# A change to a kernel

A Trainium2 kernel in raw Bass. Each change is traced through the code before it is run; then its result is given, and at the end why.

## The inputs

From the reference program:

~~~python
kernel_name = 'mk_seq_postln_d1_jaxref_r4_21fde0'
_drawn_inputs = setup_inputs
def setup_inputs(seed: int=0):
    np.random.seed(seed)
    _w = jnp.asarray
    def _L0_attn_setup():
        import jax, jax.numpy as jnp
        import numpy as np
        D_MODEL = 512
        NUM_HEADS = 16
        HEAD_DIM = D_MODEL // NUM_HEADS
        def _rotary(x, head_dim):
            T = x.shape[-2]
            pos = jnp.arange(T, dtype=jnp.float32)[:, None]
            dim = jnp.arange(head_dim // 2, dtype=jnp.float32)[None, :]
            angle = pos * (1.0 / jnp.power(10000.0, 2.0 * dim / head_dim))
            cos = jnp.cos(angle)
            sin = jnp.sin(angle)
            x1 = x[..., :head_dim // 2]
            x2 = x[..., head_dim // 2:]
            return jnp.concatenate([x1 * cos - x2 * sin, x2 * cos + x1 * sin], axis=-1)
        key = jax.random.key(seed)
        ks = jax.random.split(key, 9)
        B, T, D, H, HD = (2, 512, D_MODEL, NUM_HEADS, HEAD_DIM)
        s = 1.0 / np.sqrt(D)
        return {'x': jax.random.normal(ks[0], (B, T, D), jnp.float32), 'Wq': jax.random.normal(ks[1], (D, D), jnp.float32) * s, 'bq': jnp.zeros((D,), jnp.float32), 'Wk': jax.random.normal(ks[2], (D, HD), jnp.float32) * s, 'bk': jnp.zeros((HD,), jnp.float32), 'Wv': jax.random.normal(ks[3], (D, HD), jnp.float32) * s, 'bv': jnp.zeros((HD,), jnp.float32), 'Wo': jax.random.normal(ks[4], (D, D), jnp.float32) * s, 'bo': jnp.zeros((D,), jnp.float32)}
    _L0_attn_in = _L0_attn_setup()
    def _L0_ffn_setup():
        import jax, jax.numpy as jnp
        import numpy as np
        EPS = 1e-08
        def _quantize(w):
            gamma = jnp.mean(jnp.abs(w))
            return jnp.clip(jnp.round(w / (gamma + EPS)), -1.0, 1.0)
        def _bitlinear(x, w):
            return jnp.matmul(x, _quantize(w).T)
        key = jax.random.key(seed)
        k1, k2, k3, k4 = jax.random.split(key, 4)
        d, h = (512, 1408)
        x = jax.random.normal(k1, (4, 512, d), dtype=jnp.float32)
        w1 = jax.random.normal(k2, (h, d), dtype=jnp.float32)
        w2 = jax.random.normal(k3, (h, d), dtype=jnp.float32)
        w3 = jax.random.normal(k4, (d, h), dtype=jnp.float32)
        return {'x': x, 'w1': w1, 'w2': w2, 'w3': w3}
    _L0_ffn_in = _L0_ffn_setup()
    _d = {'L0_attn_x': _L0_attn_in['x'], 'L0_attn_Wq': _L0_attn_in['Wq'], 'L0_attn_bq': _L0_attn_in['bq'], 'L0_attn_Wk': _L0_attn_in['Wk'], 'L0_attn_bk': _L0_attn_in['bk'], 'L0_attn_Wv': _L0_attn_in['Wv'], 'L0_attn_bv': _L0_attn_in['bv'], 'L0_attn_Wo': _L0_attn_in['Wo'], 'L0_attn_bo': _L0_attn_in['bo'], 'L0_ffn_w1': _L0_ffn_in['w1'], 'L0_ffn_w2': _L0_ffn_in['w2'], 'L0_ffn_w3': _L0_ffn_in['w3']}
    _x0 = _d['L0_attn_x']
    _d['L0_attn_x'] = jax.random.normal(jax.random.fold_in(jax.random.key(seed), 1), (4, 512, 512), dtype=_x0.dtype)
    del _x0
    return _d
def setup_inputs(seed=0):
    import zlib
    import numpy as np
    out = dict(_drawn_inputs(seed))
    spreads = {'L0_attn_bq': (0.0, 0.553),
     'L0_attn_bk': (0.0, 0.764),
     'L0_attn_bv': (0.0, 0.1),
     'L0_attn_bo': (0.0, 0.1)}
    factors = {}
    for name, (base, spread) in spreads.items():
        noise = np.random.default_rng([zlib.crc32(name.encode()), seed]).standard_normal(out[name].shape)
        drawn = base * np.exp(spread * noise) if base else spread * noise
        out[name] = jnp.asarray(drawn.astype(out[name].dtype))
    for name, factor in factors.items():
        out[name] = (out[name] * factor).astype(out[name].dtype)
    return out
~~~

## The kernel

This version passes the check below. Parts that the changes do not touch are left out, as marked.

~~~python
from contextlib import ExitStack
import numpy as np
import concourse.bass as bass
from concourse import mybir
# ... lines 5 to 10 stand in the diff
P = 128
B, T, D, H, F = 4, 512, 512, 16, 1408
HD = D // H
DT = D // P
TT = T // P
HG = H * HD // P
HPG = H // HG
FT = F // P
SCALE = float(HD) ** -0.5
# ... lines 20 to 24 left out
QR = 2
SUMS = 4
PIECES = 4
SR = 3
UNITS = ["q0", "k", "q1", "q2", "q3"]
BESIDE = (["up0", "up1", "up2", "up3", "q2", "up4", "up5", "up6", "q3"]
          + [f"up{f}" for f in range(7, FT)] + ["dn0", "dn1", "dn2", "dn3"])
FIRST_Q_AT = [3, 7]
DOWN_FIRST = 4
DOWN_CUT = 7
ABS_AT = [0, 0, 1, 1, 2, 3, 4, 5, 9, 9, 10, 10]
# ... lines 36 to 41 stand in the diff
    return isinstance(period, int) and period == B
def is_last(period):
    return isinstance(period, int) and period == B - 1
def norm_count(c, ln, t):
    n = (c * 2 + ln) * TT + t
    if isinstance(c, int) and (c, ln, t) == (B - 2, 1, TT - 1):
        n += TT
    elif isinstance(c, int) and (c, ln) == (B - 1, 0):
        n -= 1
    return n + 1
def late_bank(period, use):
    return "a" if use in ("wo0", "wo2", "wo3") else "b"
def bank_uses(bank, period):
# ... lines 55 to 60 stand in the diff
        uses += [use for use in [f"{stage}{t}" for stage in ("wo", "ht") for t in range(TT)]
                 if late_bank(period, use) == bank]
    if not last and bank == "a":
        uses += ["q1"]
    for h in range(H + 1):
        use = BESIDE[h]
        if use[:1] == "q" and bank == "a" and not last:
            uses.append(use)
        elif use[:2] == "up" and not first:
            uses.append(use)
        elif use[:2] == "dn" and not first and (int(use[2:]) % 2 == 0) == (bank == "a"):
# ... lines 72 to 82 stand in the diff
        def sb(name, shape, dt=F32):
            return ctx.enter_context(nc.sbuf_tensor(name, shape, dt))
        def sem(name):
            return ctx.enter_context(nc.semaphore(name))
        wq_sb = sb("wq_sb", [P, DT, D])
        wo_sb = sb("wo_sb", [P, HG, D])
        small_sb = sb("small_sb", [P, 2 * DT * HD + HG + 1])
        q1 = sb("q1", [P, DT * F], F16)
        q2 = sb("q2", [P, DT * F], F16)
        q3 = sb("q3", [P, FT * D], F16)
        b_sb = sb("b_sb", [P, HD + D])
        table_sb = sb("table_sb", [P, 2 * T + 2 * P])
        xT_sb = sb("xT_sb", [P, DT, T])
        late = sb("late", [P, FT * T + 3 * DT * T])
# ... lines 97 to 106 stand in the diff
        sh_sb = sb("sh_sb", [P, 2 * SR])
        sums = sb("sums", [P, H, TT])
        rc = sb("rc", [P, H, TT])
        rexp = sb("rexp", [P, TT, HPG, HD])
        rT = sb("rT", [P, T])
        cx = sb("cx", [P, HG, T])
        stat = sb("stat", [P, 2, TT, 6])
        mv = sb("mv", [P, 2, TT, 2])
        rstd = sb("rstd", [P, 2, TT])
        nhalf = sb("nhalf", [P, 1])
        asum = sb("asum", [P, 3, SUMS])
        atot = sb("atot", [P, 3])
        ones = sb("ones", [P, P])
# ... lines 120 to 124 left out
        wk_sb = small_sb[:, 0:DT * HD].rearrange("p (k d) -> p k d", k=DT)
        wv_sb = small_sb[:, DT * HD:2 * DT * HD].rearrange("p (k d) -> p k d", k=DT)
        bias = small_sb[:, 2 * DT * HD:]
# ... lines 128 to 136 left out
        def bank(name):
# ... lines 138 to 141 left out
        a_ps = bank("a_ps")
        b_ps = bank("b_ps")
        wq0_in = sem("wq0_in")
        wq_in = sem("wq_in")
        small_in = sem("small_in")
# ... lines 147 to 152 left out
        ones_set = sem("ones_set")
# ... lines 154 to 159 left out
        bias_scaled = sem("bias_scaled")
        xT_in = [sem(f"xT_in{n}") for n in range(2)]
        x_in = sem("x_in")
        bo_added = sem("bo_added")
        a_filled = sem("a_filled")
        a_drained = sem("a_drained")
        b_filled = sem("b_filled")
        b_drained = sem("b_drained")
# ... lines 168 to 173 left out
        hi_done = sem("hi_done")
        lo_done = sem("lo_done")
        k_ready = sem("k_ready")
        q_in = [sem(f"q_in{j}") for j in range(HPG)]
        scored = sem("scored")
        maxed = sem("maxed")
        expd = sem("expd")
# ... lines 181 to 192 left out
        h_hi = sem("h_hi")
        h_lo = sem("h_lo")
        gated = sem("gated")
# ... lines 196 to 201 stand in the diff
        def stand(engine):
            engine.sem_inc(stood, 1)
        def ain(b, use):
            return at_use("a", b, use)
        def bin_(b, use):
            return at_use("b", b, use)
        def wide(n):
            return (a_ps, a_filled, a_drained, ain) if n % 2 == 0 else (b_ps, b_filled, b_drained, bin_)
        def late_tile(b, use):
            if is_tail(b):
                ps = (s_ps + t_ps + [c_ps] + s_ps)[TAIL.index(use)]
                return ps, tail_filled, tail_drained, lambda b, use: TAIL.index(use) + 1
            return wide(0) if late_bank(b, use) == "a" else wide(1)
        def score_ring(b):
            return SR + 1 if isinstance(b, int) and b == 0 else SR
        def score_bank(b, n):
# ... lines 218 to 223 stand in the diff
        @block.sync
        def _(sp):
            def stack(b, g):
                sp.wait_ge(hi_done, b * len(UNITS) + UNITS.index(f"q{g}") + 1)
                for j in range(HPG):
                    for r in (0, 2, 1, 3):
# ... lines 230 to 237 stand in the diff
                    sp.dma_start(xT_sb[:, :, :].rearrange("p k t -> p (k t)")[:, cols],
                                 xT[b, :, cols]).then_inc(xT_in[half], 16)
            def store(c, t):
                sp.wait_ge(normed, norm_count(c, 1, t))
                stand(sp)
                sp.dma_start(out[c, t * P:(t + 1) * P, :], h_sb[:, t, :]).then_inc(h_free, 16)
            def period(b):
                first, last = isinstance(b, int) and b == 0, isinstance(b, int) and b == B - 1
                if first:
                    sp.wait_ge(xT_in[1], 16)
                    sp.dma_start(wq_sb[:, :, P:], wq[:, P:].rearrange("(k p) n -> p k n", p=P)).then_inc(wq_in, 16)
                    sp.dma_start(stage[0][:, 0:DT * F // 2], w1[:, 0:DT * F // 2]).then_inc(w_ffn[0], 16)
                stack(b, 0)
                if first:
                    sp.dma_start(stage[0][:, DT * F // 2:], w1[:, DT * F // 2:]).then_inc(w1_rest, 16)
                    sp.dma_start(stage[1], w2).then_inc(w_ffn[1], 16)
                stack(b, 1)
                if first:
                    sp.dma_start(wo_sb[:, :, :], wo.rearrange("(k p) n -> p k n", p=P)).then_inc(wo_in, 16)
                if not first:
                    sp.wait_ge(normed, (b * 2 - 1) * TT)
                    stand(sp)
                    sp.dma_start(xb, x[b, :, :].rearrange("(t p) d -> p t d", p=P)).then_inc(x_in, 16)
                sp.wait_ge(scored, (b * H + HPG) * TT)
                stand(sp)
                stack(b, 2)
                if first:
                    sp.wait_ge(rounded, PIECES)
                    sp.dma_start(stage[2], w3).then_inc(w_ffn[2], 16)
                sp.wait_ge(scored, (b * H + 2 * HPG) * TT)
                stand(sp)
                stack(b, 3)
                if first:
                    sp.wait_ge(rounded, 2 * PIECES)
# ... lines 272 to 277 stand in the diff
                if not first:
                    for t in range(TT):
                        store(b - 1, t)
            load_xT(0)
            period(0)
            with sp.Fori(1, B - 1) as b:
                period(b)
            period(B - 1)
            for t in range(TT):
                store(B - 1, t)
            sp.wait_ge(h_free, (B + 1) * TT * 16)
        @block.gpsimd
        def _(pool):
            pool.memset(ones[:, :], 1.0).then_inc(ones_set, 1)
            pool.memset(nhalf[:, :], -0.5).then_inc(nhalf_set, 1)
            pool.wait_ge(nhalf_set, 1)
            def cosines(b, name):
                u = UNITS.index(name)
                if name == "k":
                    pool.wait_ge(b_drained, bin_(b, "k"))
                else:
                    pool.wait_ge(a_drained, ain(b, name))
                pool.wait_ge(rotated, b * len(UNITS) + u)
                pool.tensor_tensor(rot[:, 0, :], raw[:, u % 2, :], cos_sb, ALU.mult).then_inc(cos_done, 1)
                if isinstance(b, int) and b == 0 and name in POOL_ROTATES:
                    n = b * len(UNITS) + u
                    pool.wait_ge(swapped, n + 1)
                    pool.tensor_tensor(rot[:, 1, :], rot[:, 1, :], sin_sb, ALU.mult).then_inc(sin_done, 1)
                    pool.wait_ge(sin_done, n + 1)
                    pool.wait_ge(cos_done, n + 1)
                    pool.tensor_tensor(rot[:, 1, :], rot[:, 0, :], rot[:, 1, :], ALU.add).then_inc(rotated, 1)
            def round_weight(n, c):
                w, q = piece(stage[n], c, PIECES), piece((q1, q2, q3)[n], c, PIECES)
                steps = 2 * (n * PIECES + c)
                pool.tensor_scalar(w, w, thr[:, n, 0:1], ROUND, ALU.mult, ALU.add).then_inc(pool_step, 1)
# ... lines 313 to 315 left out
                pool.tensor_scalar(q, w, 1.0, -ROUND, ALU.mult, ALU.add).then_inc(rounded, 1)
            def inverse_std(c, ln, t):
# ... lines 318 to 320 left out
                pool.tensor_scalar(rstd[:, ln, t:t + 1], mv[:, ln, t, 1:2], LN_EPS, None,
                                   ALU.add).then_inc(eps_added, 1)
# ... lines 323 to 325 left out
            def period(b):
                first = isinstance(b, int) and b == 0
                cosines(b, "q0")
                cosines(b, "k")
                if not first:
                    for t in range(TT):
                        inverse_std(b - 1, 0, t)
                cosines(b, "q1")
                cosines(b, "q2")
                if first:
                    pool.wait_ge(thr_step, 2)
                    for c in range(PIECES):
                        round_weight(0, c)
                cosines(b, "q3")
                if first:
                    pool.wait_ge(thr_step, 2 * 2)
                    for c in range(PIECES):
                        round_weight(1, c)
                    pool.wait_ge(thr_step, 2 * 3)
                    for c in range(PIECES):
                        round_weight(2, c)
                pool.wait_ge(x_in, (b + 1) * 16)
                for t in range(TT):
                    pool.tensor_tensor(xb[:, t, :], xb[:, t, :], bo_sb, ALU.add).then_inc(bo_added, 1)
                if not first:
                    for t in range(TT - 1 if is_last(b) else TT):
                        inverse_std(b - 1, 1, t)
# ... lines 353 to 364 left out
        def _(act):
            act.dma_start(wq_sb[:, :, 0:P], wq[:, 0:P].rearrange("(k p) n -> p k n", p=P)).then_inc(wq0_in, 16)
            act.dma_start(small_sb[:, :], small).then_inc(small_in, 16)
            act.dma_start(table_sb[:, :], table).then_inc(table_in, 16)
            act.dma_start(b_sb[:, :], b_rows.partition_broadcast(P)).then_inc(b_in, 16)
            def unit(b, name):
# ... lines 371 to 374 left out
                if name == "k":
                    act.wait_ge(b_filled, bin_(b, name))
                    act.activation(raw[:, u % 2, :], b_ps[:, :], ACT.Identity,
                                   bias=bias[:, HG:HG + 1]).then_inc(b_drained, 1)
                else:
                    g = int(name[1:])
                    act.wait_ge(a_filled, ain(b, name))
                    act.activation(raw[:, u % 2, :], a_ps[:, :], ACT.Identity, bias=bias[:, g:g + 1],
                                   scale=-SCALE).then_inc(a_drained, 1)
            def h_high(b, t):
                ps, filled, drained, at = late_tile(b, f"ht{t}")
                act.wait_ge(filled, at(b, f"ht{t}"))
                act.activation(hT[:, 0, :, t * P:(t + 1) * P], ps[:, :].rearrange("p (k t) -> p k t", k=DT),
                               ACT.Copy, scale=H_SCALE).then_inc(h_hi, 1)
            def tanh(b, f):
                act.wait_ge(a_filled, ain(b, f"up{f}"))
                if f and is_tail(b):
                    act.wait_ge(b_drained, bin_(b, f"up{f - 1}"))
                elif f:
                    act.wait_ge(gated, (b - 1) * FT + f)
                act.activation(th[:, :], a_ps[:, :], ACT.Tanh, scale=0.5 / H_SCALE).then_inc(a_drained, 1)
            def g_high(b, f):
                if is_tail(b):
                    act.wait_ge(b_drained, bin_(b, f"up{f}"))
# ... lines 399 to 402 left out
                act.activation(gT[:, 0, f, :], gated_tile(b, f), ACT.Copy).then_inc(g_hi, 1)
            def exps(b, h, t):
                n = h * TT + t
# ... lines 406 to 413 stand in the diff
                if h >= PTR:
                    act.wait_ge(ctx_filled, b * HG + (h - PTR) // HPG + 1)
                act.activation(pt_sb[:, h % PTR, k, :], t_ps[k % 2][:, :], ACT.Copy).then_inc(pt_act, 1)
            def abs_sum(i):
# ... lines 418 to 422 left out
                act.activation(piece((q1, q2, q3)[n], c, SUMS), piece(stage[n], c, SUMS), ACT.Abs,
                               accum_out=asum[:, n, c:c + 1]).then_inc(abs_summed, 1)
            def norm_row(b, g):
                act.wait_ge(a_filled, ain(b, f"r{g}"))
                act.wait_ge(ctx_done, b * HG + g)
                act.activation(rT[:, :], a_ps[:, :], ACT.Copy).then_inc(a_drained, 1)
# ... lines 429 to 449 left out
            def heads(b):
                owed = ""
                for h in range(H + 1):
# ... lines 453 to 467 left out
                        exps(b, h, 3)
                    if h % HPG == 0 and 0 < h < H:
                        norm_row(b, h // HPG - 1)
                    if h >= 1:
                        move(b, h - 1, 2)
            def period(b):
                first = isinstance(b, int)
                unit(b, "q0")
                act.wait_ge(kv_filled, 3 * b + 1)
                act.activation(th[:, :], c_ps[:, :], ACT.Copy).then_inc(kv_drained, 1)
                unit(b, "k")
                act.wait_ge(kv_filled, 3 * b + 2)
                act.activation(vp_sb, c_ps[:, :], ACT.Copy).then_inc(kv_drained, 1)
                if not first:
                    h_high(b, 0)
                    h_high(b, 1)
                    h_high(b, 2)
                    exps(b, 0, 0)
                    exps(b, 0, 1)
                    h_high(b, 3)
                unit(b, "q1")
                if not first:
                    exps(b, 0, 2)
                (first_heads if first else heads)(b)
                norm_row(b, HG - 1)
            act.wait_ge(small_in, 16)
            act.activation(bias[:, 0:HG], bias[:, 0:HG], ACT.Copy, scale=-SCALE).then_inc(bias_scaled, 1)
            act.wait_ge(bias_scaled, 1)
            period(0)
            with act.Fori(1, B) as b:
                period(b)
            for t in range(TT):
                h_high(B, t)
            for f in range(FT):
                tanh(B, f)
                g_high(B, f)
        @block.vector
        def _(dve):
            def thresholds(n):
                dve.wait_ge(abs_total, n + 1)
                dve.tensor_reduce(atot[:, n:n + 1], c_ps[:, 0:SUMS], AX.X, ALU.add).then_inc(total_read, 1)
                dve.wait_ge(total_read, n + 1)
                dve.tensor_scalar(thr[:, n, 1:2], atot[:, n:n + 1], 1.0 / (D * F), Q_EPS, ALU.mult,
# ... lines 511 to 516 stand in the diff
                if name == "k":
                    dve.wait_ge(b_drained, bin_(b, "k"))
                else:
                    dve.wait_ge(a_drained, ain(b, name))
                dve.wait_ge(lo_done, n)
                stand(dve)
                dve.stream_shuffle(rot[:, 1, :], raw[:, u % 2, :],
                                   [(i + HD // 2) % HD for i in range(HD)]).then_inc(swapped, 1)
                if isinstance(b, int) and b == 0 and name in POOL_ROTATES:
                    return
                dve.wait_ge(swapped, n + 1)
                dve.tensor_tensor(rot[:, 1, :], rot[:, 1, :], sin_sb, ALU.mult).then_inc(sin_done, 1)
            def rotate(b, name):
                if isinstance(b, int) and b == 0 and name in POOL_ROTATES:
                    return
                n = b * len(UNITS) + UNITS.index(name)
                dve.wait_ge(sin_done, n + 1)
                dve.wait_ge(cos_done, n + 1)
                dve.tensor_tensor(rot[:, 1, :], rot[:, 0, :], rot[:, 1, :], ALU.add).then_inc(rotated, 1)
# ... lines 536 to 555 stand in the diff
                dve.scalar_tensor_tensor(out=hT[:, 1, :, t * P:(t + 1) * P],
                                         in0=ps[:, :].rearrange("p (k t) -> p k t", k=DT), scalar=H_SCALE,
                                         in1=hT[:, 0, :, t * P:(t + 1) * P], op0=ALU.mult,
                                         op1=ALU.subtract).then_inc(drained, 1)
            def gate(b, f):
                dve.wait_ge(b_filled, bin_(b, f"up{f}"))
                dve.wait_ge(a_drained, ain(b, f"up{f}"))
                if is_tail(b):
                    if f >= 2:
                        dve.wait_ge(g_low_done, f - 1)
                    dve.scalar_tensor_tensor(out=raw[:, f % 2, :], in0=th[:, :], scalar=1.0, in1=b_ps[:, :],
                                             op0=ALU.add, op1=ALU.mult).then_inc(b_drained, 1)
                else:
                    dve.scalar_tensor_tensor(out=b_ps[:, :], in0=th[:, :], scalar=1.0, in1=b_ps[:, :],
                                             op0=ALU.add, op1=ALU.mult).then_inc(gated, 1)
            def g_low(b, f):
                dve.wait_ge(g_hi, (b - 1) * FT + f + 1)
                dve.tensor_tensor(gT[:, 1, f, :], gated_tile(b, f), gT[:, 0, f, :], ALU.subtract
                                  ).then_inc(g_low_done if is_tail(b) else b_drained, 1)
# ... lines 575 to 579 left out
            def norm(c, ln, t, src):
                dve.wait_ge(rstd_done, norm_count(c, ln, t))
                to = xb if ln == 0 and is_last(c) else h_sb
                dve.tensor_scalar(to[:, t, :], src[:, t, :], mv[:, ln, t, 0:1], rstd[:, ln, t:t + 1],
                                  ALU.subtract, ALU.mult).then_inc(normed, 1)
            def ffn_out(b, t):
                ps, filled, drained, at = wide(t)
                dve.wait_ge(filled, at(b, f"dn{t}"))
                if is_tail(b):
                    dve.wait_ge(h_free, B * TT * 16)
                dve.scalar_tensor_tensor(out=h_sb[:, t, :], in0=ps[:, :], scalar=1.0 / G_SCALE,
                                         in1=(xb if is_tail(b) else h_sb)[:, t, :],
                                         op0=ALU.mult, op1=ALU.add).then_inc(drained, 1)
            def ffn_stats(b, t):
                ps, filled, drained, at = wide(t)
                dve.wait_ge(drained, at(b, f"dn{t}"))
                stats(b - 1, 1, t, h_sb)
            def attended(b, t):
                ps, filled, drained, at = late_tile(b, f"wo{t}")
                dve.wait_ge(bo_added, (b - 1) * TT + t + 1)
                dve.wait_ge(filled, at(b, f"wo{t}"))
                dve.tensor_tensor(xb[:, t, :], ps[:, :], xb[:, t, :], ALU.add).then_inc(drained, 1)
            def norm_stats(b, t):
                ps, filled, drained, at = late_tile(b, f"wo{t}")
                dve.wait_ge(drained, at(b, f"wo{t}"))
# ... lines 605 to 613 stand in the diff
                    dve.wait_ge(ctx_filled, b * HG + (h - PTR) // HPG + 1)
                dve.tensor_copy(pt_sb[:, h % PTR, k, :], t_ps[k % 2][:, :]).then_inc(pt_dve, 1)
            def reciprocals(b, g):
                dve.wait_ge(expd, b * H * TT + (g + 1) * HPG * TT)
                hs = slice(g * HPG, (g + 1) * HPG)
                dve.wait_ge(rexp_done, b * HG + g)
                dve.reciprocal(rc[:, hs, :], sums[:, hs, :]).then_inc(recip_done, 1)
                dve.wait_ge(recip_done, b * HG + g + 1)
                dve.tensor_copy(rexp[:, :, :, :], rc[:, hs, :].rearrange("p j t -> p t j").unsqueeze(3)
                                .broadcast_to([P, TT, HPG, HD])).then_inc(rexp_done, 1)
            def normalise(b, g):
# ... lines 625 to 630 stand in the diff
                        row_max(b, h, 0)
                        row_max(b, h, 1)
                    if h >= 1:
                        move(b, h - 1, 1)
                    if h - 1 in FIRST_Q_AT:
                        pairs(b, f"q{QR + FIRST_Q_AT.index(h - 1)}")
# ... lines 637 to 646 left out
                    if h - 1 in FIRST_Q_AT:
                        rotate(b, f"q{QR + FIRST_Q_AT.index(h - 1)}")
                    if h - 2 in FIRST_Q_AT:
                        halves(b, f"q{QR + FIRST_Q_AT.index(h - 2)}")
# ... lines 651 to 658 stand in the diff
                owed = ""
                for h in range(H + 1):
                    use = BESIDE[h]
# ... lines 662 to 685 left out
                    if h == 1:
                        halves(b, "q1")
                    if h and BESIDE[h - 1][:2] == "dn":
                        t = int(BESIDE[h - 1][2:])
                        ffn_out(b, t)
                        ffn_stats(b, t)
                        if t and h < H:
# ... lines 693 to 702 stand in the diff
                if first:
                    dve.wait_ge(b_in, 16)
                else:
# ... lines 706 to 708 left out
                if not first:
# ... lines 710 to 777 left out
        def _(pe):
            pe.wait_ge(wq0_in, 16)
            def project_q(b, g, tiles=range(DT)):
                if tiles[0] == 0:
                    pe.wait_ge(a_drained, ain(b, f"q{g}") - 1)
                for k in tiles:
                    mm = pe.matmul(a_ps[:, :], wq_sb[:, k, g * P:(g + 1) * P], xT_sb[:, k, :],
# ... lines 785 to 790 stand in the diff
                if not is_tail(b):
                    pe.wait_ge(drained, at(b, f"ht{t}") - 1)
                for k in range(DT):
                    mm = pe.transpose(ps[:, k * P:(k + 1) * P],
                                      (xb if is_tail(b) else h_sb)[:, t, k * P:(k + 1) * P], id_sb)
                mm.then_inc(filled, 1)
            def project_out(b, t):
                ps, filled, drained, at = late_tile(b, f"wo{t}")
                if not is_tail(b):
                    pe.wait_ge(drained, at(b, f"wo{t}") - 1)
                for g in range(HG):
                    if t == 0:
                        pe.wait_ge(ctx_done, (b - 1) * HG + g + 1)
                    mm = pe.matmul(ps[:, :], cx[:, g, t * P:(t + 1) * P], wo_sb[:, g, :],
                                   start=(g == 0), stop=(g == HG - 1))
                mm.then_inc(filled, 1)
            def up(b, f, half):
                ps, filled, drained, at = wide(half)
                w = (q1v, q2v)[half]
                if f == 0 and half == 0 and not is_tail(b):
                    pe.wait_ge(b_drained, bin_(b, "ht3"))
                pe.wait_ge(drained, at(b, f"up{f}") - 1)
# ... lines 813 to 825 left out
                mm.then_inc(filled, 1)
            def down(b, t, tiles=range(FT)):
                ps, filled, drained, at = wide(t)
                if tiles[0] == 0:
                    pe.wait_ge(drained, at(b, f"dn{t}") - 1)
# ... lines 831 to 890 left out
            def context(b, g):
# ... lines 892 to 895 left out
                pe.wait_ge(ctx_done, b * HG + g)
# ... lines 897 to 903 left out
            def total(n):
                pe.wait_ge(abs_summed, (n + 1) * SUMS)
                pe.wait_ge(ctx_done, n)
                if n == 0:
                    pe.wait_ge(ones_set, 1)
                    pe.wait_ge(kv_drained, 3)
                pe.matmul(c_ps[:, 0:SUMS], ones[:, :], asum[:, n, :], start=True, stop=True).then_inc(abs_total, 1)
# ... lines 911 to 914 left out
            def first_heads(b):
                for h in range(H + 1):
# ... lines 917 to 931 left out
                    if h < H:
                        part_of_q(b, h, 1)
                    if h % HPG == 0 and h:
# ... lines 935 to 940 stand in the diff
                    if 0 < h < H:
                        score(b, h, 0)
                        score(b, h, 1)
# ... lines 944 to 959 left out
                    if use[:2] == "dn":
                        down(b, int(use[2:]), range(DOWN_FIRST, FT if h < H else LAST_CUT if is_last(b) else DOWN_CUT))
                    if h >= 1:
                        turn(b, h - 1, 2)
# ... lines 964 to 976 stand in the diff
                    project_q(b, 1, [0, 1])
                    pe.wait_ge(table_in, 16)
                    keys(b)
                    value_parts(b)
                    project_q(b, 1, [2, 3])
                else:
                    pe.wait_ge(xT_in[0], (b + 1) * 16)
                    pe.wait_ge(xT_in[1], (b + 1) * 16)
                    project_q(b, 0)
                    key_parts(b)
                    project_out(b, 0)
                    keys(b)
                    value_parts(b)
                    project_out(b, 1)
                    project_out(b, 2)
                    turn_h(b, 0)
                    score(b, 0, 0)
                    project_out(b, 3)
                    turn_h(b, 1)
                    score(b, 0, 1)
                    score(b, 0, 2)
                    project_q(b, 1, [0, 1])
                    turn_h(b, 2)
                    project_q(b, 1, [2, 3])
                    turn_h(b, 3)
                values(b)
                (first_heads if first else heads)(b)
                if not first and not is_last(b):
                    down(b, TT - 1, range(DOWN_CUT, DOWN_CUT + 2))
                context(b, HG - 1)
                if not first and not is_last(b):
                    down(b, TT - 1, range(DOWN_CUT + 2, FT))
# ... lines 1009 to 1064 left out
~~~

## The check

Each version is built for the chip and then run in the instruction-level simulator with its race detector on. The run must end, and the outputs must be finite and agree with the reference within bounds. A version can fail by a data race, a semaphore race, a deadlock, NaN or inf, wrong values, a read of memory that it has not written, or a refusal by the build. The simulator fills memory that was never written with NaN and refuses most reads of bytes that still belong to an earlier tile.

## Change 1, to the kernel above

~~~diff
--- before.py
+++ after.py
@@ -5,6 +5,8 @@
 F32 = mybir.dt.float32
 F32R = mybir.dt.float32r
 F16 = mybir.dt.float16
+BF16 = mybir.dt.bfloat16
+I32 = mybir.dt.int32
 ALU = mybir.AluOpType
 ACT = mybir.ActivationFunctionType
 AX = mybir.AxisListType
@@ -36,6 +38,15 @@
 TOTAL_AT = [3, 7, 11]
 POOL_ROTATES = ("q1", "q2", "q3")
 ROUND = 1.5 * 2.0 ** 23
+TOP = 11
+EXPONENT = 0x7F800000
+SIZE_AT = [11, 12]
+BOUND_AT = 13
+SCALE_AT = 14
+FIRST = slice(0, 2)
+REST = slice(2, 3)
+EVERY = slice(0, 3)
+SCALE_OF = {"q0": 0, "k": 1, "q1": 2, "q2": 2, "q3": 2}
 TAIL = [f"{stage}{t}" for stage in ("wo", "ht") for t in range(TT)]
 LAST_CUT = 6
 def is_tail(period):
@@ -55,6 +66,8 @@
     first = isinstance(period, int) and period == 0
     last = is_tail(period)
     uses = []
+    if first and bank == "b":
+        uses += ["scale"]
     if not last:
         uses += ["q0"] if bank == "a" else ["k"]
     if not first and not last:
@@ -72,11 +85,15 @@
             uses.append(use)
         if h % HPG == 0 and h and bank == "a" and not last:
             uses.append(f"r{h // HPG - 1}")
+        if first and bank == "a" and h == 0:
+            uses.append("scale_rest")
+        if h == SCALE_AT and bank == "a" and not last and not is_last(period):
+            uses.append("next_scale")
     return uses
 def at_use(bank, period, use):
     count = bank_uses(bank, period).index(use) + 1
-    if isinstance(period, int) and period == 0:
-        return count
+    if isinstance(period, int):
+        return count + sum(len(bank_uses(bank, p)) for p in range(period))
     return len(bank_uses(bank, 0)) + (period - 1) * len(bank_uses(bank, None)) + count
 def layer(nc, xT, x, wq, small, wo, b_rows, w1, w2, w3, table, out):
     with ExitStack() as ctx:
@@ -97,10 +114,18 @@
         raw = sb("raw", [P, 2, T])
         rot = sb("rot", [P, 2, T])
         th = sb("th", [P, T])
-        hi = sb("hi", [P, T], F32R)
-        lo = sb("lo", [P, T], F32R)
-        q_st = sb("q_st", [P, QR * HPG, T], F32R)
-        k_st = sb("k_st", [P, T], F32R)
+        hi = sb("hi", [P, T], F16)
+        lo = sb("lo", [P, T], F16)
+        q_st = sb("q_st", [P, QR * HPG, T], F16)
+        k_st = sb("k_st", [P, T], F16)
+        wmax = sb("wmax", [P, 3])
+        bmax = sb("bmax", [P, 3])
+        xmax = sb("xmax", [P, 2])
+        part = sb("part", [P, 3])
+        power = sb("power", [P, 3])
+        grow = sb("grow", [P, 3])
+        shrink = sb("shrink", [P, 2, 2])
+        spare = sb("spare", [P, T], BF16)
         v_sb = sb("v_sb", [P, TT, HD])
         p_sb = sb("p_sb", [P, 2, TT, T])
         pt_sb = sb("pt_sb", [P, PTR, TT, T])
@@ -196,6 +221,14 @@
         g_hi = sem("g_hi")
         g_low_done = sem("g_low_done")
         h_free = sem("h_free")
+        w_sized = sem("w_sized")
+        x_sized = sem("x_sized")
+        bounded = sem("bounded")
+        power_step = sem("power_step")
+        x_merged = sem("x_merged")
+        shrink_step = sem("shrink_step")
+        grow_set = sem("grow_set")
+        shrink_set = sem("shrink_set")
         tail_filled = sem("tail_filled")
         tail_drained = sem("tail_drained")
         stood = sem("stood")
@@ -218,6 +251,8 @@
             return (s_ps + [b_ps])[n % score_ring(b)][:, :]
         def gated_tile(b, f):
             return raw[:, f % 2, :] if is_tail(b) else b_ps[:, :]
+        def sets(b, rest):
+            return 1 + rest if isinstance(b, int) and b == 0 else b + 2
         def piece(ap, c, pieces=PIECES):
             return ap[:, c * DT * F // pieces:(c + 1) * DT * F // pieces]
         block = ctx.enter_context(nc.Block())
@@ -230,8 +265,8 @@
                         half = (hi, lo)[r % 2]
                         if j == 0 and r == 1:
                             sp.wait_ge(lo_done, b * len(UNITS) + UNITS.index(f"q{g}") + 1)
-                        sp.dma_start(q_st[HD * r:HD * (r + 1), g % QR * HPG + j, :].bitcast(F32),
-                                     half[HD * j:HD * (j + 1), :].bitcast(F32)).then_inc(q_in[j], 16)
+                        sp.dma_start(q_st[HD * r:HD * (r + 1), g % QR * HPG + j, :],
+                                     half[HD * j:HD * (j + 1), :]).then_inc(q_in[j], 16)
             def load_xT(b):
                 for half in range(2):
                     cols = slice(half * DT * T // 2, (half + 1) * DT * T // 2)
@@ -272,6 +307,7 @@
                     sp.sem_inc(h_free, 16 * TT)
                     sp.dma_start(xb, x[b, :, :].rearrange("(t p) d -> p t d", p=P)).then_inc(x_in, 16)
                 if not last:
+                    sp.wait_ge(x_sized, (b + 1) * 2)
                     sp.wait_ge(a_filled, ain(b, "q3"))
                     stand(sp)
                     load_xT(b + 1)
@@ -406,8 +442,11 @@
                 act.wait_ge(maxed, b * H * TT + n + 1)
                 if t == 0:
                     act.wait_ge(transposed, b * H * TT + max(h - 1, 0) * TT)
+                if n == 0 or n == HPG * TT:
+                    act.wait_ge(shrink_set, sets(b, int(n > 0)))
                 act.activation(p_sb[:, h % 2, t, :], score_bank(b, n), ACT.Exp,
-                               bias=sh_sb[:, n % (2 * SR):n % (2 * SR) + 1], scale=-1.0,
+                               bias=sh_sb[:, n % (2 * SR):n % (2 * SR) + 1],
+                               scale=shrink[:, 1, min(h // HPG, 1):min(h // HPG, 1) + 1],
                                accum_out=sums[:, h, t:t + 1]).then_inc(expd, 1)
             def move(b, h, k):
                 act.wait_ge(transposed, b * H * TT + h * TT + k + 1)
@@ -511,6 +550,57 @@
                                   ALU.add).then_inc(thr_step, 1)
                 dve.wait_ge(thr_step, 2 * n + 1)
                 dve.reciprocal(thr[:, n, 0:1], thr[:, n, 1:2]).then_inc(thr_step, 1)
+            def x_size(b, half):
+                dve.wait_ge(xT_in[half], (b + 1) * 16)
+                if half == 0:
+                    dve.wait_ge(bounded, 0 if isinstance(b, int) and b == 0 else b + 1)
+                stand(dve)
+                dve.tensor_reduce(xmax[:, half:half + 1],
+                                  xT_sb[:, half * DT // 2:(half + 1) * DT // 2, :].rearrange("p k t -> p (k t)"),
+                                  AX.X, ALU.max, apply_absolute_value=True).then_inc(x_sized, 1)
+            def w_size(col):
+                cols = {0: wq_sb[:, :, 0:P], 1: wk_sb[:, :, :], 2: wq_sb[:, :, P:]}[col]
+                added = {0: bias[:, 0:1], 1: bias[:, HG:HG + 1], 2: bias[:, 1:HG]}[col]
+                dve.tensor_reduce(wmax[:, col:col + 1], cols, AX.XY, ALU.max,
+                                  apply_absolute_value=True).then_inc(w_sized, 1)
+                dve.tensor_reduce(bmax[:, col:col + 1], added, AX.X, ALU.max,
+                                  apply_absolute_value=True).then_inc(w_sized, 1)
+            def bound(b, cols):
+                if cols != REST:
+                    dve.wait_ge(x_sized, 2 * (b + 1))
+                    stand(dve)
+                    dve.tensor_tensor(xmax[:, 0:1], xmax[:, 0:1], xmax[:, 1:2], ALU.max).then_inc(x_merged, 1)
+                    dve.wait_ge(x_merged, b + 1)
+                dve.wait_ge(w_sized, 2 * cols.stop)
+                stand(dve)
+                dve.scalar_tensor_tensor(out=part[:, cols], in0=wmax[:, cols], scalar=xmax[:, 0:1],
+                                         in1=bmax[:, cols], op0=ALU.mult, op1=ALU.add).then_inc(bounded, 1)
+            def scales(b, cols, rest, ps, filled, drained, count):
+                n = sets(b, rest) - 1
+                dve.wait_ge(filled, count)
+                stand(dve)
+                dve.tensor_scalar(power[:, cols], ps[:, cols], 2.0 ** -50, 2.0 ** 60, ALU.max,
+                                  ALU.min).then_inc(drained, 1)
+                dve.wait_ge(drained, count)
+                stand(dve)
+                dve.tensor_scalar(power[:, cols].bitcast(I32), power[:, cols].bitcast(I32), EXPONENT, None,
+                                  ALU.bitwise_and).then_inc(power_step, 1)
+                dve.wait_ge(power_step, n + 1)
+                stand(dve)
+                dve.tensor_scalar(grow[:, cols].bitcast(I32), power[:, cols].bitcast(I32), -1.0,
+                                  float((254 + TOP) << 23), ALU.mult, ALU.add).then_inc(grow_set, 1)
+            def shrinks(b, cols, rest):
+                n = sets(b, rest)
+                part_of = slice(0, 1) if cols == FIRST else slice(1, 2) if cols == REST else slice(0, 2)
+                qs = power[:, 0:1] if cols == FIRST else power[:, 2:3] if cols == REST else power[:, 0:3:2]
+                if not (isinstance(b, int) and b == 0):
+                    dve.wait_ge(expd, b * H * TT)
+                dve.wait_ge(power_step, n)
+                stand(dve)
+                dve.tensor_scalar(shrink[:, 0, part_of], qs, power[:, 1:2], 2.0 ** (-2 * TOP), ALU.mult,
+                                  ALU.mult).then_inc(shrink_step, 1)
+                dve.tensor_scalar(shrink[:, 1, part_of], qs, power[:, 1:2], -2.0 ** (-2 * TOP), ALU.mult,
+                                  ALU.mult).then_inc(shrink_set, 1)
             def pairs(b, name):
                 u = UNITS.index(name)
                 n = b * len(UNITS) + u
@@ -536,20 +626,26 @@
             def halves(b, name):
                 n = b * len(UNITS) + UNITS.index(name)
                 dve.wait_ge(rotated, n + 1)
+                col = SCALE_OF[name]
+                dve.wait_ge(grow_set, sets(b, int(col == 2)))
                 if name == "k":
-                    dve.tensor_copy(k_st[0:64, :], rot[0:64, 1, :]).then_inc(k_ready, 1)
-                    dve.tensor_copy(k_st[64:128, :], rot[64:128, 1, :]).then_inc(hi_done, 1)
+                    dve.tensor_scalar(k_st[0:64, :], rot[0:64, 1, :], grow[0:64, col:col + 1], None,
+                                      ALU.mult).then_inc(k_ready, 1)
+                    dve.tensor_scalar(k_st[64:128, :], rot[64:128, 1, :], grow[64:128, col:col + 1], None,
+                                      ALU.mult).then_inc(hi_done, 1)
                     dve.wait_ge(hi_done, n + 1)
-                    dve.tensor_tensor(k_st[64:128, :], rot[64:128, 1, :], k_st[64:128, :].bitcast(F32),
-                                      ALU.subtract).then_inc(lo_done, 1)
+                    dve.scalar_tensor_tensor(out=k_st[64:128, :], in0=rot[64:128, 1, :],
+                                             scalar=grow[64:128, col:col + 1], in1=k_st[64:128, :],
+                                             op0=ALU.mult, op1=ALU.subtract).then_inc(lo_done, 1)
                 else:
                     g = int(name[1:])
                     for j in range(HPG):
                         dve.wait_ge(q_in[j], (b * HG + g) * 16 * 4)
-                    dve.tensor_copy(hi[:, :], rot[:, 1, :]).then_inc(hi_done, 1)
+                    dve.tensor_scalar(hi[:, :], rot[:, 1, :], grow[:, col:col + 1], None,
+                                      ALU.mult).then_inc(hi_done, 1)
                     dve.wait_ge(hi_done, n + 1)
-                    dve.tensor_tensor(lo[:, :], rot[:, 1, :], hi[:, :].bitcast(F32),
-                                      ALU.subtract).then_inc(lo_done, 1)
+                    dve.scalar_tensor_tensor(out=lo[:, :], in0=rot[:, 1, :], scalar=grow[:, col:col + 1],
+                                             in1=hi[:, :], op0=ALU.mult, op1=ALU.subtract).then_inc(lo_done, 1)
             def h_low(b, t):
                 ps, filled, drained, at = late_tile(b, f"ht{t}")
                 dve.wait_ge(h_hi, (b - 1) * TT + t + 1)
@@ -605,9 +701,13 @@
                 stats(b - 1, 0, t, xb)
             def row_max(b, h, t):
                 n = h * TT + t
+                j = min(h // HPG, 1)
+                if n == 0 or n == HPG * TT:
+                    dve.wait_ge(shrink_set, sets(b, int(n > 0)))
                 dve.wait_ge(scored, b * H * TT + n + 1)
-                dve.tensor_reduce(sh_sb[:, n % (2 * SR):n % (2 * SR) + 1], score_bank(b, n), AX.X,
-                                  ALU.min).then_inc(maxed, 1)
+                stand(dve)
+                dve.tensor_scalar(spare[:, :], score_bank(b, n), shrink[:, 0, j:j + 1], None, ALU.mult, ALU.min,
+                                  accum_out=sh_sb[:, n % (2 * SR):n % (2 * SR) + 1]).then_inc(maxed, 1)
             def move(b, h, k):
                 dve.wait_ge(transposed, b * H * TT + h * TT + k + 1)
                 if h >= PTR:
@@ -625,6 +725,13 @@
                 dve.wait_ge(ctx_filled, b * HG + g + 1)
                 dve.wait_ge(a_drained, ain(b, f"r{g}"))
                 dve.tensor_tensor(cx[:, g, :], c_ps[:, :], rT[:, :], ALU.mult).then_inc(ctx_done, 1)
+            def next_scales(b, h):
+                if h in SIZE_AT:
+                    x_size(b + 1, SIZE_AT.index(h))
+                if h == BOUND_AT:
+                    bound(b + 1, EVERY)
+                if h == SCALE_AT:
+                    scales(b + 1, EVERY, 1, a_ps, a_filled, a_drained, ain(b, "next_scale"))
             def first_heads(b):
                 for h in range(H + 1):
                     if h < H:
@@ -651,8 +758,14 @@
                     if h == 0:
                         pairs(b, "q1")
                         rotate(b, "q1")
+                        dve.wait_ge(wq_in, 16)
+                        w_size(2)
+                        bound(b, REST)
                     if h == 1:
+                        scales(b, REST, 1, a_ps, a_filled, a_drained, ain(b, "scale_rest"))
+                        shrinks(b, REST, 1)
                         halves(b, "q1")
+                    next_scales(b, h)
                     if h in TOTAL_AT:
                         thresholds(TOTAL_AT.index(h))
             def heads(b):
@@ -693,10 +806,24 @@
                             norm(b - 1, 1, t - 1, h_sb)
                     if h >= 1:
                         move(b, h - 1, 3)
+                    if not is_last(b):
+                        next_scales(b, h)
             def period(b):
                 first = isinstance(b, int) and b == 0
                 if first:
+                    dve.wait_ge(wq0_in, 16)
+                    dve.wait_ge(small_in, 16)
+                    dve.wait_ge(bias_scaled, 1)
+                    x_size(b, 0)
+                    w_size(0)
+                    w_size(1)
+                    x_size(b, 1)
+                    bound(b, FIRST)
+                    scales(b, FIRST, 0, b_ps, b_filled, b_drained, bin_(b, "scale"))
+                    shrinks(b, FIRST, 0)
                     dve.wait_ge(table_in, 16)
+                else:
+                    shrinks(b, EVERY, 1)
                 pairs(b, "q0")
                 rotate(b, "q0")
                 halves(b, "q0")
@@ -785,6 +912,10 @@
                                    start=(k == 0), stop=(k == DT - 1))
                 if tiles[-1] == DT - 1:
                     mm.then_inc(a_filled, 1)
+            def add_parts(cols, n, ps, filled, drained, count):
+                pe.wait_ge(bounded, n)
+                pe.wait_ge(drained, count - 1)
+                pe.matmul(ps[:, cols], ones[:, :], part[:, cols], start=True, stop=True).then_inc(filled, 1)
             def turn_h(b, t):
                 ps, filled, drained, at = late_tile(b, f"ht{t}")
                 pe.wait_ge(normed, norm_count(b - 1, 0, t))
@@ -935,6 +1066,10 @@
                         turn_sums(b, h // HPG - 1)
                     if h in TOTAL_AT:
                         total(TOTAL_AT.index(h))
+                    if h == 0:
+                        add_parts(REST, 2, a_ps, a_filled, a_drained, ain(b, "scale_rest"))
+                    if h == SCALE_AT:
+                        add_parts(EVERY, b + 3, a_ps, a_filled, a_drained, ain(b, "next_scale"))
             def heads(b):
                 for h in range(H + 1):
                     use = BESIDE[h]
@@ -964,13 +1099,18 @@
                         turn(b, h - 1, 3)
                     if h % HPG == 0 and h:
                         turn_sums(b, h // HPG - 1)
+                    if h == SCALE_AT and not is_last(b):
+                        add_parts(EVERY, b + 3, a_ps, a_filled, a_drained, ain(b, "next_scale"))
             def period(b):
                 first = isinstance(b, int) and b == 0
                 if first:
                     pe.wait_ge(xT_in[0], 16)
                     project_q(b, 0, [0, 1])
                     pe.wait_ge(xT_in[1], 16)
-                    project_q(b, 0, [2, 3])
+                    project_q(b, 0, [2])
+                    pe.wait_ge(ones_set, 1)
+                    add_parts(FIRST, 1, b_ps, b_filled, b_drained, bin_(b, "scale"))
+                    project_q(b, 0, [3])
                     pe.wait_ge(small_in, 16)
                     key_parts(b)
                     pe.wait_ge(wq_in, 16)
~~~

### Trace

1. Hunks in order.
- Dtypes BF16 and I32; constants TOP, SIZE_AT, BOUND_AT, SCALE_AT, the column slices, SCALE_OF.
- `bank_uses`: "scale" (bank b, period 0), "scale_rest" (bank a, period 0, h 0), "next_scale" (bank a, h 14, unless `is_last` or tail).
- `at_use`: an integer period now sums the lengths of all earlier periods; the symbolic form stays.
- hi, lo, q_st, k_st become F16; eight small tiles are added, spare among them.
- Eight semaphores; `sets`; stack DMAs without bitcast; `load_xT` waits for `x_sized`.
- ACT `exps`: wait on `shrink_set`, scale from shrink.
- DVE: x_size, w_size, bound, scales, shrinks; `halves` scaled by grow; `row_max` with an accumulator; calls in first_heads, heads and period.
- PE: `add_parts` in period 0, at h 0, and at h 14.

2. Is the scale arithmetic sound? `grow` bits are (265 - e)<<23 for a power with exponent field e, so grow = 2^11/power. The multiples of 2^23 keep few significant bits, so the fp32 ALU is exact on them. Power is clamped to 2^-50..2^60, so e lies in 77..187 and the result stays positive and below 2^31. Scores grow by 2^22/(pq*pk), and shrink is pq*pk*2^-22, positive in slot 0 and negative in slot 1. `row_max` takes the min of the shrunk negative scores, and `exps` uses the same bias with the negative scale. This agrees with the old formula.

3. Can fp16 overflow? `part` sums wmax*xmax over partitions but takes a max over the four k tiles, so it can miss a factor 4; rotation can add 1.41. The scaled value stays below 2^12 * 4 * 1.41, about 23200, under 65504. The hi/lo split keeps about 22 bits. Closed.

4. Do the new counts match? `bounded`: FIRST gives 1, REST 2, EVERY for period 1 gives 3. `add_parts` waits 1, 2, then b+3 = 3 at b = 0, 4 at b = 1, 5 at b = 2. `x_size(1, 0)` waits bounded 2, already reached. `power_step` for period 1: n = sets(1,1)-1 = 2, waits 3. `shrink_set`: 1, 2, then b+2, as `exps` and `row_max` ask. `shrinks` waits `expd` b*64 before it overwrites the previous period's shrink. These meet.

5. Who writes the operands of the first bound? DVE waits `wq0_in`, `small_in`, `bias_scaled` and each `xT_in`; `w_size(2)` follows `wq_in`. `ones` is covered by `ones_set` on PE. `spare` is never read, and its writes all come from DVE, whose queue the Trainium skill's PSUM page calls strict FIFO. The accumulator takes a PSUM input with an SBUF output, which is legal.

6. Does `load_xT(b+1)` stall against `x_size(b+1)`? sp waits `x_sized` 2(b+1), met by period b's own sizes, and a_filled for q3 (h 8). DVE waits for the loaded data at h 11. In period 0 sp also needs rounded 8, which needs thresholds(1) at h 7. No cycle.

7. Bank order in period 0. Bank b: scale, then k. Bank a: q0, q1, scale_rest, q2, r0, q3, r1, r2, next_scale, r3. `add_parts(FIRST)` sits between q0's tiles but targets b_ps, another bank. The body of `part_of_q` is left out, so the place where q2 begins is not confirmed.

8. Bank a in a middle period near the end: up10 and r2 at h 12, dn0 at 13, next_scale at 14, dn2 at 15, r3 at 16. PE's `add_parts` at h 14 waits for dn0's drain, which DVE makes at h 14 in `ffn_out` before `next_scales`. A middle period is consistent.

9. Is the last period counted alike by every engine? `bank_uses("a", 3)` has no "next_scale" because `is_last(3)` is true. PE's `heads` skips it by `if h == SCALE_AT and not is_last(b)`, and DVE skips it by `if not is_last(b)`. sp calls `period(B - 1)` with an integer. ACT does not: its loop is `with act.Fori(1, B) as b: period(b)`, so its third trip is period 3 with a symbolic b. `is_last` requires an integer, so ACT counts with the symbolic list, which includes "next_scale".

10. The PE and DVE outer loops are left out. Their printed code depends on `is_last(b)`, PE's for LAST_CUT and DVE's for `next_scales`; for those branches to act, the last period there is an integer. Under a symbolic third trip, `x_size(4, 0)` would wait for xT_in 80, while sp loads only four periods (64), which would also stop.

11. Which ACT waits follow h 14 on bank a in period 3? q and up uses end by h 12, where counts agree: both forms give len0 + 2*lenN plus the same index. The only later one is `norm_row(b, HG - 1)`, with `act.wait_ge(a_filled, ain(b, "r3"))`. Let N be PE's fill number of r3 in period 3. The integer list ends dn0, dn2, r3, while the symbolic list ends dn0, next_scale, dn2, r3. ACT therefore waits for N+1 after `turn_sums` has raised a_filled only to N.

12. Can another fill supply N+1? The next bank-a fill is tail `up0`. The tail's `wo` and `ht` uses raise `tail_filled`, not a_filled. PE reaches up0 only after tail `project_out(4, 0)`, which waits ctx_done 3*4+4 = 16. That comes from DVE's normalise of group 3, whose `dve.wait_ge(a_drained, ain(b, "r3"))` needs N drains. The Nth drain is the one ACT makes after its wait in `norm_row`. Without it, the wo, norm, ht and up chain never starts. The cycle is ACT on a_filled, PE on ctx_done, DVE on a_drained.

13. Did the old counts allow this? Before the change, period 3's printed uses had the same length as a middle period's, so the symbolic ACT trip agreed. The new conditional entry is the first printed one to differ between 3 and the symbolic period; the `at_use` edit corrects integer periods only.

14. Weighing: scaling, new operands and first reads hold up as printed. The mismatch of one on a_filled is independent of schedule and stops ACT at r3 of the last period. No earlier race shows in the printed lines. The forecast is a hang near the end of period 3.

Verdict before the run: it deadlocks (chance of passing: 4 in 100).

### Result

The version failed with a data race.

~~~text
RaceCondition: Single-core race (core 0)
WRITE(spare) without proper synchronization with prior op WRITE(spare) which is DVE instruction #26, but this WRITE is only synchronized with DVE instructions through #24.
Prior Instruction I-1765 : DVE TensorScalarPtr out=[dt.bfloat16@spare_set:[[512, 128], [1, 512]], dt.float32@sh_sb_set:[[6, 128], [1, 1]]] in=[dt.float32@s_ps0_set:[[512, 128], [1, 512]], dt.float32@shrink_set:[[4, 128], [1, 1]]] op0=AluOpType.mult reverse0=False op1=AluOpType.min reverse1=False apply_transpose=False is_tensor_scalar_addr=False is_scalar_tensor_tensor=False is_tensor_tensor_scan=False negate_second_output=False  update:S[maxed]++1
Current Instruction I-1768 : DVE TensorScalarPtr out=[dt.bfloat16@spare_set:[[512, 128], [1, 512]], dt.float32@sh_sb_set+1:[[6, 128], [1, 1]]] in=[dt.float32@s_ps1_set:[[512, 128], [1, 512]], dt.float32@shrink_set:[[4, 128], [1, 1]]] op0=AluOpType.mult reverse0=False op1=AluOpType.min reverse1=False apply_transpose=False is_tensor_scalar_addr=False is_scalar_tensor_tensor=False is_tensor_tensor_scan=False negate_second_output=False  update:S[maxed]++1
~~~

## Trying a fix

The message names two writes of `spare`: I-1765 and I-1768, `row_max` of tiles 0 and 1, with outputs in columns 0 and 1 of `sh_sb`. I-1765 is DVE instruction #26; I-1768 is synchronized only through #24. The change's `dve.tensor_scalar(spare[:, :], ...)` adds one shared full-width output, but `row_max` waits only on `scored`, which PE raises without depending on the preceding `maxed`. Queue order, on which step 5 relied, is not completion. Every tile must wait for its predecessor's `maxed`, b*H*TT + n, which also covers period boundaries without another buffer. Steps 9 to 12 describe a separate fault: ACT's symbolic last trip counts `next_scale`, PE and DVE do not. A matching fill and drain there avoids peeling ACT, whose left-out lines likely distinguish integer periods.

~~~diff
--- before.py
+++ after.py
@@ -88,5 +88,5 @@
         if first and bank == "a" and h == 0:
             uses.append("scale_rest")
-        if h == SCALE_AT and bank == "a" and not last and not is_last(period):
+        if h == SCALE_AT and bank == "a" and not last:
             uses.append("next_scale")
     return uses
@@ -705,4 +705,5 @@
                 if n == 0 or n == HPG * TT:
                     dve.wait_ge(shrink_set, sets(b, int(n > 0)))
+                dve.wait_ge(maxed, b * H * TT + n)
                 dve.wait_ge(scored, b * H * TT + n + 1)
                 stand(dve)
@@ -809,4 +810,6 @@
                     if not is_last(b):
                         next_scales(b, h)
+                    elif h == SCALE_AT:
+                        scales(b + 1, EVERY, 1, a_ps, a_filled, a_drained, ain(b, "next_scale"))
             def period(b):
                 first = isinstance(b, int) and b == 0
@@ -1100,6 +1103,7 @@
                     if h % HPG == 0 and h:
                         turn_sums(b, h // HPG - 1)
-                    if h == SCALE_AT and not is_last(b):
-                        add_parts(EVERY, b + 3, a_ps, a_filled, a_drained, ain(b, "next_scale"))
+                    if h == SCALE_AT:
+                        add_parts(EVERY, b + (2 if is_last(b) else 3), a_ps, a_filled, a_drained,
+                                  ain(b, "next_scale"))
             def period(b):
                 first = isinstance(b, int) and b == 0
~~~

Each write of `spare` now follows completion of its predecessor; the wait asks for exactly the tiles already issued, so it adds no cycle. In period 3, PE waits for `bounded` 5, already reached, and DVE drains the extra fill; `power_step` reaches 6. The recomputed `power` and `grow` have no later printed use there. Integer and symbolic lists agree. The remaining risk is bank a's left-out order, especially where q2 begins, or another hidden race. Chance of passing: 70 in 100.

The patched version passed the check.

The pass confirms that the `maxed` wait cures the race; the patched version was not run on a chip. The dummy `next_scale` was not tested alone. "must wait for its predecessor's `maxed`" holds only with one `spare`, and tile 0 of a later period is already ordered by the wait of `shrinks` on `expd`, since ACT's `exps` waits on `maxed`. "waits only on `scored`" omits `shrink_set` at tiles 0 and `HPG * TT`. The message bears out the remark on PE's `scored` for tiles 0 and 1; for other tiles that remark, like the one on ACT's left-out lines, is a guess.

## Why change 1 failed

The rule, from the message: a DVE rewrite of the same bytes must be ordered after the earlier write's completion, even though DVE made that write too. Before the change, `tensor_reduce` wrote only a column of `sh_sb`, and neighbouring calls used different columns.

On a chip `spare` is never read, so whichever write lands last harms nothing; the accumulator column differs per call. The Trainium skill's VectorE page documents a stale same-engine read after write, not a harmful write after write. This failure is the checker's objection only.

The trace in hindsight. Step 5 took issue order for completion order. The printed code shows otherwise: `dve.wait_ge(power_step, n + 1)` stands between DVE's own operations on `power`.

Steps 9 to 12 named a second fault, the symbolic last trip on ACT. The printed count of `next_scale` supports it if PE and DVE take the last period as an integer, which step 10 infers because their outer loops are left out; the patched version makes the counts agree. But the failing run stopped at the race, and no run had the race mended with the counts left apart, so the hang was never seen.

Step 14's "No earlier race shows in the printed lines" is false: the race occurs in the first scores. The verdict of a deadlock is wrong for the same reason.

To carry over. When a change makes successive DVE instructions write the same bytes, a throwaway output included, check that each rewrite is ordered after the completion of the earlier write, directly or through waits on other engines, even when nobody reads the bytes.
